# A change to a kernel

A Trainium2 kernel in raw Bass. Each change is traced through the code before it is run; then its result is given, and at the end why.

## The inputs

From the reference program:

~~~python
kernel_name = 'mk_gps_d1_gnn_r32_751fc2'
~~~

The reference program's inputs, by name, type and shape:

~~~text
x: float32 [3125, 256]
src: int32 [50000]
dst: int32 [50000]
edge_weight: float32 [50000]
L0_gnn_weight: float32 [64, 256]
L0_gnn_gamma: float32 [256]
L0_gnn_beta: float32 [256]
L0_mix_ln1_g: float32 [256]
L0_mix_ln1_b: float32 [256]
L0_mix_Wx: float32 [256, 256]
L0_mix_bx: float32 [256]
L0_mix_Wq: float32 [32, 4]
L0_mix_Wk: float32 [32, 4]
L0_mix_Wv: float32 [32, 32]
L0_mix_Wo: float32 [256, 256]
L0_mix_bo: float32 [256]
L0_mix_ln2_g: float32 [256]
L0_mix_ln2_b: float32 [256]
L0_mix_W1: float32 [256, 1024]
L0_mix_b1: float32 [1024]
L0_mix_W2: float32 [1024, 256]
L0_mix_b2: float32 [256]
L0_ffn_W_gat: float32 [256, 16]
L0_ffn_att_src: float32 [4, 4]
L0_ffn_att_dst: float32 [4, 4]
L0_ffn_b_gat: float32 [16]
L0_ffn_ln_gamma: float32 [16]
L0_ffn_ln_beta: float32 [16]
L0_ffn_W1: float32 [4, 256, 512]
L0_ffn_b1: float32 [4, 512]
L0_ffn_W2: float32 [4, 512, 256]
L0_ffn_b2: float32 [4, 256]
L0_ffn_edge_index: int32 [2, 32768]
~~~

## The kernel

This version passes the check below. Parts that the changes do not touch are left out, as marked.

~~~python
from contextlib import ExitStack
import concourse.bass as bass
from concourse import mybir
from concourse.alu_op_type import AluOpType as ALU
ACT = mybir.ActivationFunctionType
AX = mybir.AxisListType
F32, F16, I32, U32 = mybir.dt.float32, mybir.dt.float16, mybir.dt.int32, mybir.dt.uint32
ds = bass.ds
P = 128
N, D = 3125, 256
T = 25
LAST = N - (T - 1) * P
NP = T * P
# ... lines 14 to 21 left out
E2, C2 = 32768, 256
# ... lines 23 to 28 left out
NE, FE = 4, 512
# ... lines 30 to 33 left out
PART = 5
PARTS_N = T // PART
HALF = 3 * PART
GROUPS = T // 4
RING, LEAD = 6, 6
# ... lines 39 to 46 stand in the diff
LOADS = ["x", "src", "dst", "edge_weight", "L0_gnn_weight", "L0_gnn_gamma", "L0_gnn_beta", "L0_mix_ln1_g",
         "L0_mix_ln1_b", "L0_mix_Wx", "L0_mix_bx", "L0_mix_Wq", "L0_mix_Wk", "L0_mix_Wv", "L0_mix_Wo",
         "L0_mix_bo", "L0_mix_ln2_g", "L0_mix_ln2_b", "L0_mix_W1", "L0_mix_b1", "L0_mix_W2", "L0_mix_b2",
         "L0_ffn_W_gat", "L0_ffn_att_src", "L0_ffn_att_dst", "L0_ffn_b_gat", "L0_ffn_ln_gamma",
         "L0_ffn_ln_beta", "L0_ffn_W1", "L0_ffn_b1", "L0_ffn_W2", "L0_ffn_b2", "L0_ffn_edge_index"]
class Chain:
    def __init__(self, eng, sem):
        self.eng, self.sem, self.n = eng, sem, 0
    def __call__(self, ins):
        ins.then_inc(self.sem, 1)
        self.n = self.n + 1
        self.eng.wait_ge(self.sem, self.n)
    def go(self, ins):
        ins.then_inc(self.sem, 1)
        self.n = self.n + 1
    def join(self):
        self.eng.wait_ge(self.sem, self.n)
    def apart(self, count, at_once, step):
        with self.eng.Fori(0, count // at_once) as i:
            for q in range(at_once):
                step(i * at_once + q).then_inc(self.sem, 1)
        self.n = self.n + count
        self.join()
    def loop(self, count, per, body):
        base = self.n
        with self.eng.Fori(0, count) as i:
# ... lines 73 to 78 left out
def columns_at(at):
    first = max(0, min(STEPS, at - COLUMNS_AT))
    return range(C2 * first // STEPS, C2 * min(STEPS, max(0, at + 1 - COLUMNS_AT)) // STEPS)
def columns_of(first, last):
    return range(C2 * first // SHARES, C2 * last // SHARES)
def tiles_in_pairs(eng, work):
    with eng.Fori(0, T // 2) as i:
# ... lines 86 to 88 left out
def tiles_ahead(eng, ahead, work):
    ahead(0, 0)
    with eng.Fori(0, T // 2) as i:
# ... lines 92 to 112 left out
def build(nc, A, out):
    with ExitStack() as ctx:
        def sb(name, shape, dt=F32):
            return ctx.enter_context(nc.sbuf_tensor(name, shape, dt))
        def sem(name):
            return ctx.enter_context(nc.semaphore(name))
        X = sb("X", [P, T, D])
        XN = sb("XN", [P, T, D])
        RQ = sb("RQ", [P, 8208])
        RR = sb("RR", [P, 11264])
        RT = sb("RT", [P, 6400])
        def cut(region, start, *shape):
            size = 1
            for s in shape:
                size *= s
            v = region[:, start:start + size]
            if len(shape) == 2:
                return v.rearrange("p (a b) -> p a b", a=shape[0])
            if len(shape) == 3:
                return v.rearrange("p (a b c) -> p a b c", a=shape[0], b=shape[1])
            return v
        xn_flat = XN[:, :, :].rearrange("p t d -> p (t d)")
# ... lines 135 to 139 left out
        at = C1 * T // 2
# ... lines 141 to 148 left out
        AG = XN[:, :, :]
# ... lines 150 to 165 left out
        G = cut(RR, 0, C2, ROW2)
# ... lines 167 to 179 left out
        tmp_s = RT[:, 0:13 * C1]
        stat = cut(RT, 0, 3, D)
        ring_s = [cut(RT, 768 + D * b, D) for b in range(2)]
        lhs = [cut(RT, 5376 + P // 2 * s, P // 2).bitcast(F16) for s in range(RING)]
        rhs = [cut(RR, 10240 + C2 * s, C2).bitcast(F16) for s in range(4)]
        rhs += [cut(RT, 5760 + C2 * s, C2).bitcast(F16) for s in range(RING - 4)]
        ROWS = [cut(RT, D * s, D) for s in range(16)]
        SW = [cut(RT, 4096 + P * r, P) for r in range(8)]
        H2T = [cut(RT, 1280 + 1024 * b, KT, 512) for b in range(2)]
        W2s = cut(RT, 3328, FM, D)
        EHID = [cut(RT, 16 * ROW2 + 2048 * b, EM, 512) for b in range(2)]
        crows = cut(RT, 16 * ROW2 + 4096, GH, P)
        weight = cut(RT, 4992, GH, P)
# ... lines 193 to 195 left out
        ident = sb("ident", [P, P])
        tri = sb("tri", [P, P])
        low = sb("low", [P, P])
        ones = sb("ones", [P, P])
# ... lines 200 to 213 left out
        Wo, WH = sb("Wo", [P, KT, D]), sb("WH", [P, KT, D])
        Wc, bc = sb("Wc", [P, KT, QKVN]), sb("bc", [P, QKVN])
        Wg = sb("Wg", [P, KT, ROW2])
# ... lines 217 to 223 stand in the diff
        DG = cut(RS, 3 * P, GH, P)
        HT = cut(RS, 7 * P, T, ROW2)
        DG2 = cut(RS, 7 * P + T * ROW2, GH, P)
# ... lines 227 to 240 left out
        gates = sb("gates", [P, T, NE])
        rank = sb("rank", [P, T, NE])
        gstat = sb("gstat", [P, T, 2])
        y_ring = [ring_n[0][:, :], ring_n[1][:, :]] + [r[:, :, :].rearrange("p a b -> p (a b)") for r in ring_t]
# ... lines 245 to 251 stand in the diff
        recs = nc.dram_tensor("recs", [P * CH, 4], F32, kind="Internal").ap()
        table2 = nc.dram_tensor("table2", [NP, ROW2], F32, kind="Internal").ap()
        corr = nc.dram_tensor("corr", [NP + P, ROW2], F32, kind="Internal").ap()
        firsts = nc.dram_tensor("firsts", [P * C2 + NP, GH], F32, kind="Internal").ap()
        sums2 = nc.dram_tensor("sums2", [P * C2, ROW2], F32, kind="Internal").ap()
        y_dram = nc.dram_tensor("y_dram", [NE, NP, D], F32, kind="Internal").ap()
        (consts, padded, x_in, src_padded, src_in, dst_in, weight_in, recs_filled, edges2_in, recs_zeroed, bd_zeroed, weights_in, signs,
         vec_step, stats_ready, root_ready, cnt_ready, pre_ready, pos1_ready, wxt_ready, wxt_out, wc_ready,
         wc_out, hh_ready, xr_ready, tp_done, t_out, proj_done, proj_out, sup_ready, mlp_in, recs_back,
         kmax_in, kmax_out, exp_go, exp_done, kv_done, kv_out, qc_ready, qt_done, qt_out, at_done, at_out,
# ... lines 262 to 268 stand in the diff
                "vec_step stats_ready root_ready cnt_ready pre_ready pos1_ready wxt_ready wxt_out wc_ready "
                "wc_out hh_ready xr_ready tp_done t_out proj_done proj_out sup_ready mlp_in recs_back "
                "kmax_in kmax_out exp_go exp_done kv_done kv_out qc_ready qt_done qt_out at_done at_out "
# ... lines 272 to 282 stand in the diff
        N_CONSTS = 11
        col = lambda v, k: v.rearrange("(k p) -> p k", k=k)
        weights = [(g1[:, :], col(A["L0_mix_ln1_g"], KT)), (b1[:, :], col(A["L0_mix_ln1_b"], KT)),
# ... lines 286 to 306 left out
        for r in range(4):
            for c in range(4):
# ... lines 309 to 317 stand in the diff
        def _(sp):
            for b in range(2):
                sp.sem_inc(sup_out[b], 16)
            for s in range(4):
                sp.sem_inc(y_out[s], 16)
# ... lines 323 to 331 left out
            sp.dma_start(recs.rearrange("(p c) f -> p (c f)", p=P), RT[:, 0:CH * 4]).then_inc(recs_zeroed, 16)
            sp.dma_start(firsts[0:P * C2, :].rearrange("(p c) f -> p (c f)", p=P), RT[:, 0:C2 * GH]).then_inc(recs_zeroed, 16)
            x = A["x"]
            sp.dma_start(X[:, 0:T - 1, :], x[0:(T - 1) * P, :].rearrange("(t p) d -> p t d", p=P)).then_inc(x_in, 16)
            sp.dma_start(X[0:LAST, T - 1, :], x[(T - 1) * P:N, :]).then_inc(x_in, 16)
# ... lines 337 to 343 left out
            sp.wait_ge(corr_blank, 2)
            sp.dma_start(corr.rearrange("(p t) f -> p (t f)", p=P), blank.rearrange("p t f -> p (t f)")).then_inc(corr_zeroed, 16)
            sp.wait_ge(corr_zeroed, 16)
# ... lines 347 to 352 left out
            sp.dma_start(dedge[1:P, 0:1], DSTS[0:P - 1, C2 - 1:C2]).then_inc(edge_in, 16)
            sp.dma_start(nedge[0:P - 1, 0:1], DSTS[1:P, 0:1]).then_inc(edge_in, 16)
# ... lines 355 to 362 stand in the diff
                        sp.wait_ge(eo_out, g * 8 + (2 + 2 * e + h + 1))
                        sp.dma_start(y_dram[e, ds((4 * g + 2 * h) * P, 2 * P), :].rearrange("(t p) d -> p t d", p=P),
                                     y_ring[(2 * e + h) % 4].rearrange("p (t d) -> p t d", t=2)).then_inc(y_out[(2 * e + h) % 4], 16)
# ... lines 366 to 386 stand in the diff
                    sp.dma_start(out[g * 512:(g + 1) * 512, :].rearrange("(t p) d -> p t d", p=P),
                                 X[:, 4 * g:4 * g + 4, :]).then_inc(out_done, 16)
                else:
                    sp.dma_start(out[(T - 1) * P:N, :], X[0:LAST, T - 1, :]).then_inc(out_done, 16)
            sp.wait_ge(out_done, 16 * (GROUPS + 1))
        @block.gpsimd
        def _(gp):
# ... lines 394 to 396 left out
            gp.memset(RT[:, 0:CH * 4], 0.0).then_inc(padded, 1)
            gp.memset(X[:, T - 1, :], 0.0).then_inc(padded, 1)
# ... lines 399 to 407 left out
            gp.memset(ones[:, :], 1.0).then_inc(consts, 1)
# ... lines 409 to 412 left out
            gp.memset(blank, 0.0).then_inc(corr_blank, 1)
            gp.wait_ge(corr_blank, 1)
            gp.memset(blank[:, :, 0:GH], -BIG).then_inc(corr_blank, 1)
# ... lines 416 to 431 left out
            for c in range(C1):
                h, turn = c // BATCH % 2, c // (2 * BATCH)
                for piece, (first, last) in enumerate(STARTS):
                    if c == first:
                        gp.wait_ge(pos1_ready, piece + 1)
# ... lines 437 to 443 left out
            for j in range(CH):
                if j >= 16:
# ... lines 446 to 455 stand in the diff
                h, turn = c // BATCH2 % 2, c // (2 * BATCH2)
                if c % BATCH2 == 0 and turn:
                    gp.wait_ge(rows2_in[h], 16 * BATCH2 * turn)
                gp.indirect_dma_start(G[:, c, :], None, table2, at_index(SRCSI, c)).then_inc(rows2_in[h], 16)
            gp.wait_ge(sums_out, 16 * len(PIECES))
            gp.wait_ge(ends_ready, 1)
            for t in range(T):
                if t == 16:
                    gp.wait_ge(corr_ready, 1)
                    gp.indirect_dma_start(corr, at_index(corri, 0), crow, None).then_inc(corr_out, 16)
                gp.indirect_dma_start(nodes[:, t, :], None, sums2, at_index(endi, t)).then_inc(nodes_in, 16)
        @block.scalar
        def _(act):
# ... lines 469 to 474 left out
            act.sem_inc(eo_out, 2)
# ... lines 476 to 485 left out
            for k in range(KT):
                act.activation(WxT[:, k, :], B[k][:, 0:D], ACT.Copy).then_inc(wxt_out, 1)
            act.wait_ge(weights_in, 16 * len(weights))
            def place(t, b):
                act.wait_ge(tp_done, t + 1)
                act.activation(ring_n[b][:, 0:D], XN[:, t, :], ACT.Copy).then_inc(xr_ready, 1)
            def turned(t, b):
                act.wait_ge(tp_done, 2 + t + 1)
                act.wait_ge(proj_done, t + 1)
                act.activation(ring_t[b][:, 0:2, :].rearrange("p k n -> p (k n)"), B[b][:, 0:D], ACT.Copy).then_inc(t_out, 1)
# ... lines 496 to 498 left out
            tiles_ahead(act, place, turned)
# ... lines 500 to 504 left out
            def place_q(t, b):
                act.wait_ge(qt_done, t + 1)
                act.activation(ring_n[b][:, 0:QN], QKV[:, t, 0:QN], ACT.Copy).then_inc(qc_ready, 1)
            def turned_q(t, b):
                act.wait_ge(qt_done, 2 + t + 1)
                act.wait_ge(at_done, t + 1)
                act.activation(ring_t[b][0:QN, 0, :], B[b][0:QN, 0:P], ACT.Copy).then_inc(qt_out, 1)
# ... lines 512 to 529 left out
            act.activation(POSI[:, :], REC[:, 0:CH, 0], ACT.Copy).then_inc(chunks_ready, 1)
            def weigh(j):
                act.wait_ge(pick_ready, j // BUNCH + 1)
                act.activation(SW[j % 8], of_chunk[j // BUNCH % 2][:, :, j % BUNCH], ACT.Copy,
# ... lines 534 to 541 left out
            parts = [(n, AG[:, PART * n:PART * n + PART, :], SQ[:, PART * n:PART * n + PART, :]) for n in range(PARTS_N)]
# ... lines 543 to 547 left out
            for n, ag, sq in parts:
                act.wait_ge(bn_go, 3 + PARTS_N + n + 1)
                act.activation(ag, ag, ACT.Tanh).then_inc(act_bn, 1)
            root(4, rstd[:, 0:HALF], mv[:, 0:HALF, 1])
            def turned3(t, b):
                act.wait_ge(tp3_done, 2 + t + 1)
                act.wait_ge(h_done, t + 1)
                act.activation(ring_t[b][:, 0:2, :].rearrange("p k n -> p (k n)"), B[b][:, 0:D], ACT.Copy).then_inc(t3_out, 1)
                act.activation(X2T[:, :, ds(t * P, P)], B[b][:, 0:D].rearrange("p (k n) -> p k n", k=KT), ACT.Copy).then_inc(t3_out, 1)
# ... lines 557 to 560 left out
            def gelus(g, e, tiles):
                act.wait_ge(eo_done, (8 * g + 2 * e + 2) if tiles == 4 or e < 2 else 8 * GROUPS + 3 + e)
# ... lines 563 to 565 left out
                                   bias=eb1[:, e, m:m + 1], scale=1.0).then_inc(ehid_out, 1)
            def emit(g, e, tiles):
                for h in range(2 if tiles == 4 else 1):
# ... lines 569 to 584 stand in the diff
                act.dma_start(sums2.rearrange("(p c) f -> p c f", p=P)[:, first:last, :], G[:, first:last, :]).then_inc(sums_out, 16)
            def piece(k):
                act.wait_ge(esc_go, k + 1)
                width = PIECES[k][1] - PIECES[k][0]
                act.activation(drop[:, 0:width, :], drop[:, 0:width, :], ACT.Exp).then_inc(esc_done, 1)
                if k:
                    piece_out(k - 1)
            moe(0, 4)
# ... lines 593 to 603 stand in the diff
                act.wait_ge(node_go, merge + 1)
                act.activation(nexp, nexp, ACT.Exp).then_inc(node_done, 1)
            root(6, gstat[:, :, 1], gstat[:, :, 1])
            act.wait_ge(gate_go, 1)
            act.activation(rank[:, :, :], gates[:, :, :], ACT.Exp).then_inc(gate_done, 1)
            act.wait_ge(gates_ready, 1)
            for i, g in enumerate(ORDER):
                width = 4 * P if g < GROUPS else P
                act.wait_ge(gt_done, i + 1)
                if i >= 2:
                    act.wait_ge(gb_done, i - 1)
                act.activation(gT[i % 2][:, 0:width], B[i % 2][0:NE, 0:width], ACT.Copy).then_inc(gt_out, 1)
# ... lines 616 to 622 stand in the diff
            mm, tr = nc.tensor.matmul, nc.tensor.transpose
            pe.sem_inc(tp_done, 2)
            pe.sem_inc(proj_done, 2)
# ... lines 626 to 636 left out
            def prefix(k, keys):
                pe.wait_ge(cnt_ready, k)
                mm(B[7][:, 0:keys], tri[:, :], cnts[:, 0, 0:keys], start=True, stop=True)
                mm(B[7][:, 64:64 + keys], ones[:, :], cnts[:, 0, 0:keys], start=True, stop=True).then_inc(pre_ready, 1)
            prefix(1, T)
            pe.wait_ge(weights_in, 16 * len(weights))
            for k in range(KT):
                for m in range(KT):
                    last = tr(B[k][:, P * m:P * m + P], Wx[:, m, P * k:P * k + P], ident[:, :])
            last.then_inc(wxt_ready, 1)
            pe.wait_ge(wxt_out, 2)
            for m in range(KT):
                for k in range(KT):
                    mm(B[2 + m][:, 0:QKVN], WxT[:, k, P * m:P * m + P], BD[:, k, :], start=(k == 0), stop=(k == KT - 1))
            pe.wait_ge(signs, 1)
            for k in range(KT):
                last = mm(B[4][:, 0:QKVN], bxb[:, k, :], BD[:, k, :], start=(k == 0), stop=(k == KT - 1))
            last.then_inc(wc_ready, 1)
            pe.wait_ge(wc_out, 3)
            def turn(t, b):
# ... lines 657 to 659 left out
                for k in range(4):
                    last = tr(B[b][:, P * k:P * k + P], ring_n[b][:, P * k:P * k + P], ident[:, :])
                last.then_inc(tp_done, 1)
            def project(t, b):
                pe.wait_ge(t_out, 6 + 3 * t + 3)
                pe.wait_ge(proj_out, t + 1)
                for k in range(KT):
                    mm(B[2 + b][:, 0:D], ring_t[b][:, k, :], WH[:, k, :], start=(k == 0), stop=(k == KT - 1))
                for k in range(KT):
                    last = mm(B[4 + b][:, 0:QKVN], ring_t[b][:, 2 + k, :], Wc[:, k, :], start=(k == 0), stop=(k == KT - 1))
# ... lines 670 to 672 left out
            tr(B[6][0:QN, 0:P], small[:, 0:QN], ident[:, :]).then_inc(kmax_out, 1)
            pe.wait_ge(kmax_in, 2)
            mm(B[7][:, 128:128 + QN], ones[0:QN, :], small[0:QN, 64:64 + QN], start=True, stop=True).then_inc(kmax_out, 1)
# ... lines 676 to 690 left out
            def turn_q(t, b):
                pe.wait_ge(qc_ready, t + 1)
                pe.wait_ge(qt_out, t + 1)
                tr(B[b][0:QN, 0:P], ring_n[b][:, 0:QN], ident[:, :]).then_inc(qt_done, 1)
            def attend(t, b):
                pe.wait_ge(qt_out, 2 + t + 1)
                pe.wait_ge(at_out, t + 1)
                mm(B[2 + b][:, 0:D], ring_t[b][0:QN, 0, :], stat[0:QN, 1, :], start=True, stop=True).then_inc(at_done, 1)
# ... lines 699 to 737 left out
            def histogram(b):
                pe.wait_ge(hist_ready, b + 1)
                for q in range(BUNCH):
                    mm(B[5][:, 0:T], of_place[b % 2][:, :, q], of_tile[b % 2][:, :, q], start=(b == 0 and q == 0),
                       stop=(BUNCH * b + q == C2 - 1), skip_group_check=True).then_inc(hist_used, 1)
            for j in range(CH):
# ... lines 744 to 747 left out
                mm(B[j // 2 % 4][:, 0:D], SW[j % 8], ROWS[j % 16], start=(j % 2 == 0), stop=(j % 2 == 1)).then_inc(seg_done, 1)
                n, at = pass_at(j)
                if at == PREFIX_AT:
                    prefix(2 + n, BASE)
                columns(n, columns_at(at - 1))
# ... lines 753 to 758 left out
            for t in range(7):
                mm(B[4][:, 0:D], ones[:, :], AG[:, t, :], start=(t == 0), stop=False)
            pe.wait_ge(bn_go, 2)
            for t in (0, 1, 2, 3, 8):
                last = mm(B[4][:, 0:D], ones[:, :], SQ[:, t, :], start=False, stop=(t == 8))
            last.then_inc(bn_done, 1)
            for t in range(HALF):
                if t % PART == 0:
                    pe.wait_ge(act_bn, t // PART + 1)
                mm(B[5][:, 0:D], ones[:, :], SQ[:, t, :], start=(t == 0), stop=False)
            pe.wait_ge(bn_go, 3 + PARTS_N)
            for t in range(HALF, HALF + PART):
                mm(B[5][:, 0:D], ones[:, :], SQ[:, t, :], start=False, stop=False)
            mm(B[5][:, 0:D], ones[0:LAST, :], SQ[0:LAST, T - 1, :], start=False, stop=True).then_inc(bn_done, 1)
            def turn3(t, b):
                pe.wait_ge(n3_ready, t + 1)
                pe.wait_ge(t3_out, 2 * t + 2)
                for k in range(KT):
                    last = tr(B[b][:, P * k:P * k + P], ring_n[b][:, P * k:P * k + P], ident[:, :])
                last.then_inc(tp3_done, 1)
            def project3(t, b):
                pe.wait_ge(t3_out, 4 + 2 * t + 2)
                pe.wait_ge(h_out, t + 1)
                for k in range(KT):
# ... lines 783 to 790 stand in the diff
                for m in range(EM):
                    pe.wait_ge(ehid_out, 16 * g + 4 * e + m + 1)
                    for k in range(KT):
                        last = mm(B[2 + m % 2][:, 0:n], EW1[:, e, k, P * m:P * m + P],
                                  X2T[:, k, g * 512:g * 512 + n], start=(k == 0), stop=(k == KT - 1))
                    last.then_inc(ep_done, 1)
            def second(g, e, tiles):
                pe.wait_ge(ehid_out, 2 + 16 * g + 4 * e + 4)
                for h in range(2 if tiles == 4 else 1):
                    n, b = (2 * e + h, h) if tiles == 4 else (e, e % 2)
                    pe.wait_ge(eo_out, 8 * g + n + 1)
                    for j in range(2 if tiles == 4 else 1):
                        for k in range(EM):
                            last = mm(B[4 + b][:, D * j:D * j + D], EHID[e % 2][:, k, P * (2 * h + j):P * (2 * h + j) + P],
                                      EW2[:, e, k, :], start=(k == 0), stop=(k == EM - 1))
                    last.then_inc(eo_done, 1)
            def moe(g, tiles):
                first(g, 0, tiles)
                for e in range(NE):
# ... lines 810 to 816 stand in the diff
            mm(B[6][:, :], ones[:, :], DG.rearrange("p a b -> p (a b)"), start=True, stop=True).then_inc(carry_done, 1)
            pe.wait_ge(carry_go, 3)
            mm(B[7][:, :], ones[:, :], DG2.rearrange("p a b -> p (a b)"), start=True, stop=True).then_inc(carry_done, 1)
            pe.wait_ge(carry_go, 5)
            for h in range(GH):
                last = mm(B[1][:, 5 * h:5 * h + 5], weight[:, h, :], small[:, 32 + 5 * h:37 + 5 * h], start=True, stop=True)
            last.then_inc(carry_done, 1)
            pe.wait_ge(gates_ready, 1)
            def turn_gates(i):
                g = ORDER[i]
                if i >= 2:
                    pe.wait_ge(gt_out, i - 1)
                for j in range(4 if g < GROUPS else 1):
                    last = tr(B[i % 2][0:NE, P * j:P * j + P], gates[:, 4 * g + j, :], ident[:, :])
# ... lines 831 to 833 left out
            for i, g in enumerate(ORDER):
                if i < GROUPS:
                    turn_gates(i + 1)
# ... lines 837 to 850 stand in the diff
            v = Chain(ve, vec_step)
            ts, tt, stt, cp = ve.tensor_scalar, ve.tensor_tensor, ve.scalar_tensor_tensor, ve.tensor_copy
# ... lines 853 to 857 left out
            ve.sem_inc(h_out, 2)
            ve.wait_ge(consts, N_CONSTS)
            v(ts(ident[:, :], iota_f[:, :], rowid[:, 0:1], None, ALU.is_equal))
# ... lines 861 to 875 left out
            for first, last in STARTS:
# ... lines 877 to 879 left out
                for key in range(T):
                    if first:
                        v.go(ts(is_key[:, key, :], K16[:, first:last], float(key), 0.0, ALU.is_equal, ALU.add, accum_out=count[:, key:key + 1]))
                    else:
                        v.go(ts(is_key[:, key, :], K16[:, first:last], float(key), None, ALU.is_equal))
            v.join()
            def cumulate(piece):
                first, last, is_key, upto_here, flat, flat_upto = piece
                v(scan(flat_upto, flat, zero.to_broadcast([P, T * (last - first)]), 0.0, ALU.add, ALU.max))
            def before_key(piece):
                first, last, is_key, upto_here, flat, flat_upto = piece
                v.go(ve.memset(at_end[:, 0:1], 0.0))
# ... lines 892 to 897 left out
            v(stt(REC[:, 0:C1, 1], blk, -float(P), lo, ALU.mult, ALU.add))
# ... lines 899 to 907 left out
            for piece in pieces:
# ... lines 909 to 917 left out
                for keys in (range(13), range(13, T)):
# ... lines 919 to 922 left out
                    while left > 1:
                        keep = (left + 1) // 2
# ... lines 925 to 1024 left out
            stt(stat[0:QN, 0, :], B[6][0:QN, 0:D], small[0:QN, 128:129], hmask[:, :], ALU.mult, ALU.mult).then_inc(kv_out, 1)
# ... lines 1026 to 1072 left out
            def ranks(n):
# ... lines 1074 to 1085 left out
                for keys in (range(8), range(8, BASE)):
# ... lines 1087 to 1093 left out
                    while left > 2:
                        keep = (left + 1) // 2
# ... lines 1096 to 1126 left out
            def mlp_added(g, b, tiles, ahead):
# ... lines 1128 to 1130 left out
                for j in range(tiles):
                    t = 4 * g + j
                    tt(X[:, t, :], X[:, t, :], XN[:, t, :], ALU.add).then_inc(fx_added, 1)
                for j in range(tiles):
                    t = 4 * g + j
                    ve.wait_ge(fx_added, t + 1)
                    tt(X[:, t, :], X[:, t, :], rowv[:, 1, :], ALU.add).then_inc(bias_added, 1)
                for j in range(tiles):
# ... lines 1139 to 1143 left out
                    tt(X[:, t, :], X[:, t, :], B[4 + j % 2][:, 0:D], ALU.add).then_inc(op_added, 1)
# ... lines 1145 to 1213 left out
            def add(pair, at_block):
                ve.wait_ge(seg_done, 2 * pair + 2)
                ve.wait_ge(seg_added, pair + 4)
                place = AG[:, ds(at_block, 1), :].rearrange("p a d -> p (a d)")
                tt(place, place, B[pair % 4][:, 0:D], ALU.add).then_inc(seg_added, 1)
# ... lines 1219 to 1224 left out
            for j in range(CH):
# ... lines 1226 to 1234 left out
                n, at = pass_at(j)
# ... lines 1236 to 1266 left out
            ve.wait_ge(act_bn, PARTS_N)
            upper = SQ[:, HALF:HALF + PART - 1, :]
            tt(upper, upper, SQ[:, HALF + PART:T - 1, :], ALU.add).then_inc(bn_go, 1)
            ve.wait_ge(act_bn, PARTS_N + 1)
# ... lines 1271 to 1275 left out
            def add_part(n):
                ag, x1 = parts[n][1:]
                ve.wait_ge(act_bn, PARTS_N + 1 + n + 1)
                v(tt(x1, x1, ag, ALU.add))
            def spread_of(t):
                v.go(ve.bn_stats(st6[:, t, :], X[:, t, :]))
            for n in range(HALF // PART):
                add_part(n)
                for t in range(PART * n, PART * n + PART):
# ... lines 1285 to 1288 left out
            def second_half():
                for n in range(HALF // PART, PARTS_N):
                    add_part(n)
                    yield
                    for t in range(PART * n, PART * n + PART):
# ... lines 1294 to 1298 left out
            def center3(t, b):
                ve.wait_ge(tp3_done, t + 1)
                ts(ring_n[b][:, 0:D], X[:, t, :], mv[:, t, 0:1], rstd[:, ds(t, 1)],
                   ALU.subtract, ALU.mult).then_inc(n3_ready, 1)
            def h_read(t, b):
                ve.wait_ge(h_done, 2 + t + 1)
                cp(HT[:, t, :], B[2 + b][:, 0:ROW2]).then_inc(h_out, 1)
# ... lines 1306 to 1314 left out
                    center3(t + 2, t % 2)
                h_read(t, t % 2)
# ... lines 1317 to 1323 stand in the diff
            v(ts(goes_on, first_, -1.0, 1.0, ALU.mult, ALU.add))
            v(ts(DG[:, 0, :], ident[:, :], DSTS[:, 0:1], None, ALU.mult))
            ts(DG[:, 1, :], ident[:, :], DSTS[:, C2 - 1:C2], None, ALU.mult).then_inc(carry_go, 1)
            ve.wait_ge(carry_done, 1)
            v(stt(M2, B[6][:, 0:P], DSTS[:, C2 - 1:C2], tri[:, :], ALU.is_equal, ALU.mult))
            v(stt(MADD, B[6][:, P:2 * P], DSTS[:, 0:1], low[:, :], ALU.is_equal, ALU.mult))
# ... lines 1330 to 1336 left out
            v(ts(spare, rowid[:, :], float(NP), None, ALU.add))
# ... lines 1338 to 1342 left out
            v(tt(loop, HT[:, :, 0:GH], HT[:, :, GH:2 * GH], ALU.add))
            v(stt(loop, loop, 0.2, loop, ALU.mult, ALU.max))
            ve.wait_ge(head_in, 16)
            ve.wait_ge(begin_in, 16)
            v(ve.memset(begin[:, 0:1, :], 0.0))
            for k, (c0, c1) in enumerate(PIECES):
# ... lines 1349 to 1352 left out
                if k:
                    v(cp(small[:, 4:8], ad[:, c0 - PIECES[k - 1][0] - 1, :]))
                else:
                    v(cp(small[:, 4:8], head[:, GH:2 * GH]))
                for h in range(GH):
                    v.go(scan(ad[:, 0:w, h], goes_on[:, here], begin[:, here, h], small[:, 4 + h:5 + h], ALU.mult, ALU.add))
                v.join()
                v(tt(own[:, 0:w, :], G[:, here, 0:GH], ad[:, 0:w, :], ALU.add))
                v(stt(esc[:, 0:w, :], own[:, 0:w, :], 0.2, own[:, 0:w, :], ALU.mult, ALU.max))
                for h in range(GH):
                    v.go(scan(G[:, here, h], bar[:, here], esc[:, 0:w, h], (G[:, c0 - 1, h:h + 1] if k else -BIG), ALU.add, ALU.max))
                v.join()
                some_bar = bar[:, here].unsqueeze(2).to_broadcast([P, w, GH])
                if k:
                    v(tt(drop[:, 0:w, 0:GH], G[:, c0 - 1:c1 - 1, 0:GH], some_bar, ALU.add))
                else:
                    v(ve.memset(drop[:, 0:1, 0:GH], -BIG))
                    v(tt(drop[:, 1:w, 0:GH], G[:, c0:c1 - 1, 0:GH], bar[:, c0 + 1:c1].unsqueeze(2).to_broadcast([P, w - 1, GH]), ALU.add))
                v(tt(drop[:, 0:w, 0:GH], drop[:, 0:w, 0:GH], G[:, here, 0:GH], ALU.subtract))
                tt(drop[:, 0:w, GH:2 * GH], esc[:, 0:w, :], G[:, here, 0:GH], ALU.subtract).then_inc(esc_go, 1)
                ve.wait_ge(esc_done, k + 1)
# ... lines 1374 to 1381 left out
                ve.sem_inc(sums_ready, 1)
            def edge_rows(diag, edge):
# ... lines 1384 to 1386 left out
                ve.sem_inc(carry_go, 1)
# ... lines 1388 to 1392 left out
            ve.wait_ge(carry_done, 2)
# ... lines 1394 to 1396 left out
            ve.wait_ge(carry_done, 3)
# ... lines 1398 to 1400 left out
            ve.sem_inc(carry_go, 1)
            ve.wait_ge(esc_done, len(PIECES) + 1)
            tt(weight, weight, M2.unsqueeze(1).to_broadcast([P, GH, P]), ALU.mult).then_inc(carry_go, 1)
            ve.wait_ge(carry_done, 4)
            v.go(cp(crow[:, GH:2 * GH].unsqueeze(2), by_five(B[1][:, 0:SUMS])[:, :, 0:1]))
            v(cp(crow[:, 2 * GH:ROW2].rearrange("p (h e) -> p h e", e=NE), by_five(B[1][:, 0:SUMS])[:, :, 1:NE + 1]))
            ve.sem_inc(corr_ready, 1)
# ... lines 1408 to 1410 left out
            def shares_of(k, a, b):
# ... lines 1412 to 1414 left out
                ve.sem_inc(node_go, 1)
                ve.wait_ge(node_done, k)
# ... lines 1417 to 1419 left out
            ve.wait_ge(corr_in, 16)
# ... lines 1421 to 1443 left out
            v(red(gstat[:, :, 0], nodes2, AX.X, ALU.add))
# ... lines 1445 to 1447 left out
            v(red(gstat[:, :, 1], nodes3, AX.X, ALU.add))
# ... lines 1449 to 1456 left out
            v(red(gates[:, :, :], nodes2.rearrange("p t (h e) -> p t e h", e=NE), AX.X, ALU.add))
            v(ts(gates[:, :, :], gates[:, :, :], 1.0 / GH, None, ALU.mult))
            for e in range(NE):
                me = gates[:, :, e:e + 1]
                if e:
                    v(tt(nodes3[:, :, 0:e], gates[:, :, 0:e], me.to_broadcast([P, T, e]), ALU.is_ge))
                v(ve.memset(nodes3[:, :, e:e + 1], 0.0))
                if e + 1 < NE:
                    v(tt(nodes3[:, :, e + 1:NE], gates[:, :, e + 1:NE], me.to_broadcast([P, T, NE - 1 - e]), ALU.is_gt))
                v(red(nodes3[:, :, 4 + e], nodes3[:, :, 0:NE], AX.X, ALU.add))
            v(ts(nodes3[:, :, 4:8], nodes3[:, :, 4:8], 1.5, None, ALU.is_lt))
            v(red(gstat[:, :, 0], gates[:, :, :], AX.X, ALU.max))
            tt(gates[:, :, :], gates[:, :, :], gstat[:, :, 0:1].to_broadcast([P, T, NE]), ALU.subtract).then_inc(gate_go, 1)
            ve.wait_ge(gate_done, 1)
            v(tt(gates[:, :, :], rank[:, :, :], nodes3[:, :, 4:8], ALU.mult))
            v(red(gstat[:, :, 0], gates[:, :, :], AX.X, ALU.add))
            v(cp(small[:, 0:T], gstat[:, :, 0]))
            v(ve.reciprocal(small[:, 0:T], small[:, 0:T]))
# ... lines 1475 to 1486 stand in the diff
                    tiles = X[:, 4 * g + 2 * k:min(T, 4 * g + 2 * k + 2), :].rearrange("p t d -> p (t d)")
                    v.go(tt(tiles, tiles, B[2 + 2 * (i % 2) + k][:, 0:(2 * D if g < GROUPS else D)], ALU.add))
# ... lines 1489 to 1491 left out
def kernel(**inputs):
# ... lines 1493 to 1504 left out
    return r.results[0]["out_0"]
~~~

## The check

Each version is built for the chip and then run in the instruction-level simulator with its race detector on. The run must end, and the outputs must be finite and agree with the reference within bounds. A version can fail by a data race, a semaphore race, a deadlock, NaN or inf, wrong values, a read of memory that it has not written, or a refusal by the build. The simulator fills memory that was never written with NaN and refuses most reads of bytes that still belong to an earlier tile. The race detector takes semaphore waits and drains, with what follows from them, as order. Queue order serves between TensorE's matmuls and transposes, except in the row-tile case below; on another engine it does not order a compute instruction's write after an earlier compute instruction's read, whatever the distance. It also counts as data races, when nothing orders them, two engines on one PSUM bank and 32-partition quadrant, reads included; two matmuls from different row tiles of one tiling mode into one bank and quadrant; and two Pool instructions in which different Q7 cores both read or both write the same 16 partitions, the cores being counted from each operand's start partition. A wait on an engine's compute instruction covers its earlier compute instructions. Most reads of SBUF or PSUM bytes last written under another tensor's name are refused, padding included.

## Change 1, to the kernel above

~~~diff
--- before.py
+++ after.py
@@ -39,8 +39,9 @@
 PASS_AT, PREFIX_AT, COLUMNS_AT, STEPS = (None, 0, 200), 10, 32, 160
 COUNT_AT = PASS_AT[2] + COLUMNS_AT + STEPS + 4
 BUNCH = 8
-PIECES = ((0, 48), (48, 96), (96, 144), (144, 192), (192, 208), (208, 240), (240, 256))
-ORDER = (2, 3, 4, 0, 1, 5, 6)
+PIECES = ((0, 48), (48, 96), (96, 144), (144, 192), (192, 224), (224, 240), (240, 256))
+ORDER = (5, 2, 3, 4, 0, 1, 6)
+KEPT = GROUPS - 1
 SHARES = 48 * GROUPS
 BIG = 1.0e30
 ROUND = 12582912.0
@@ -217,7 +218,7 @@
         attn_w = sb("attn_w", [P, 5, GH * NE])
         RS = sb("RS", [P, 2048])
         REC = cut(RS, 0, CH + 16, 4)
-        diag = [cut(xn_flat, NE * 4 * D + 8 * P * b, 2, 4 * P).rearrange("p e (t n) -> p e t n", t=4) for b in range(2)]
+        diag = [cut(xn_flat, NP + 512 * (GROUPS - 1) + 2 * P * b, 2, P) for b in range(2)]
         gT = [RS[0:NE, 512 * b:512 * b + 512] for b in range(2)]
         M2 = cut(RS, 0, P)
         MADD = cut(RS, P, P)
@@ -245,7 +246,12 @@
         y_of = lambda region, start, tiles: region[:, start:start + NE * tiles * D].rearrange(
             "p (e t d) -> p e t d", e=NE, t=tiles)
         Y = [y_of(RR, 1600, 4), y_of(RR, 1600 + NE * 4 * D, 4), y_of(RQ, 0, 4), y_of(RQ, NE * 4 * D, 4),
-             y_of(xn_flat, 0, 4), y_of(RT, 0, 4), y_of(RT, NE * 4 * D, 1)]
+             y_of(RT, 0, 4)]
+        def results(g, e):
+            if g < KEPT:
+                return Y[g][:, e, :, :]
+            at, tiles = (0, 4) if g < GROUPS else (512 * (GROUPS - 2), 1)
+            return cut(xn_flat, at + NP * (e // 2) + tiles * D * (e % 2), tiles, D)
         B = [ctx.enter_context(nc.psum_tensor(f"bank{i}", [P, 512], F32)) for i in range(8)]
         which = B[4][:, :].bitcast(F16).rearrange("p (k c) -> p k c", c=BUNCH)
         table1 = nc.dram_tensor("table1", [NP, D], F32, kind="Internal").ap()
@@ -262,7 +268,7 @@
          n2_ready, tp2_done, t2_out, hp_done, hid_out, op_done, fx_added, bias_added, op_added, perm_ready, perm_used, place_ready, pick_ready, hist_ready, hist_used,
          sorted2_ready, edge_in, idx2_ready, ends_ready, begins_ready, begin_out, begin_in, chunks_ready, sw_ready, seg_done,
          seg_added, bn_go, bn_done, act_bn, experts_in, n3_ready, tp3_done, t3_out, h_done, h_out,
-         tab2_ready, tab2_out, carry_go, carry_done, esc_go, esc_done, sums_ready, sums_out, head_in, corr_blank, corr_zeroed, corr_ready, corr_out, corr_in, node_go, node_done,
+         tab2_out, carry_go, carry_done, esc_go, esc_done, sums_ready, sums_out, head_in, corr_blank, corr_zeroed, corr_ready, corr_out, corr_in, node_go, node_done,
          nodes_in, gate_go, gate_done, ep_done, ehid_out, eo_done, eo_out, gates_ready, gt_done, gt_out, diag_ready, gb_done, gb_added, combined, out_done) = (
             sem(n) for n in (
                 "consts padded x_in src_padded src_in dst_in weight_in recs_filled edges2_in recs_zeroed bd_zeroed weights_in signs "
@@ -272,11 +278,11 @@
                 "n2_ready tp2_done t2_out hp_done hid_out op_done fx_added bias_added op_added perm_ready perm_used place_ready pick_ready hist_ready hist_used "
                 "sorted2_ready edge_in idx2_ready ends_ready begins_ready begin_out begin_in chunks_ready sw_ready seg_done "
                 "seg_added bn_go bn_done act_bn experts_in n3_ready tp3_done t3_out h_done h_out "
-                "tab2_ready tab2_out carry_go carry_done esc_go esc_done sums_ready sums_out head_in corr_blank corr_zeroed corr_ready corr_out corr_in node_go node_done "
+                "tab2_out carry_go carry_done esc_go esc_done sums_ready sums_out head_in corr_blank corr_zeroed corr_ready corr_out corr_in node_go node_done "
                 "nodes_in gate_go gate_done ep_done ehid_out eo_done eo_out gates_ready gt_done gt_out diag_ready gb_done gb_added combined out_done").split())
         sup_out = [sem(f"sup_out{b}") for b in range(2)]
         y_out = [sem(f"y_out{i}") for i in range(4)]
-        y_in = [sem(f"y_in{g}") for g in range(GROUPS + 1)]
+        y_in = [sem(f"y_in{g}") for g in range(KEPT)]
         scattered = [sem(f"scattered{h}") for h in range(2)]
         slot = [sem(f"slot{i}") for i in range(16)]
         rows2_in = [sem(f"rows2_in{h}") for h in range(2)]
@@ -309,9 +315,8 @@
                 weights.append((WH[64 * (r % 2):64 * (r % 2) + 64, r // 2, 64 * c:64 * c + 64],
                                 A["L0_gnn_weight"][:, 64 * PARTS[r][c]:64 * PARTS[r][c] + 64]))
         def load_y(eng, g):
-            tiles = 4 if g < GROUPS else 1
             for e in range(NE):
-                eng.dma_start(Y[g][:, e, :, :], y_dram[e, g * 512:g * 512 + tiles * P, :].rearrange(
+                eng.dma_start(results(g, e), y_dram[e, g * 512:(g + 1) * 512, :].rearrange(
                     "(t p) d -> p t d", p=P)).then_inc(y_in[g], 16)
         block = ctx.enter_context(nc.Block())
         @block.sync
@@ -355,8 +360,10 @@
             sp.wait_ge(seg_added, 4 + CH // 2)
             sp.dma_start(EW1, A["L0_ffn_W1"].rearrange("e (k p) n -> p e k n", p=P)).then_inc(experts_in, 16)
             sp.dma_start(EW2, A["L0_ffn_W2"].rearrange("e (k p) n -> p e k n", p=P)).then_inc(experts_in, 16)
-            sp.wait_ge(tab2_ready, 1)
-            sp.dma_start(table2.rearrange("(t p) f -> p t f", p=P), HT).then_inc(tab2_out, 16)
+            for n in range(PARTS_N):
+                sp.wait_ge(h_out, 2 + PART * n + PART)
+                sp.dma_start(table2.rearrange("(t p) f -> p t f", p=P)[:, PART * n:PART * n + PART, :],
+                             HT[:, PART * n:PART * n + PART, :]).then_inc(tab2_out, 16)
             def store_y(g):
                 for e in range(NE):
                     for h in range(2):
@@ -366,21 +373,21 @@
             store_y(0)
             sp.wait_ge(begin_out, 16 * T)
             sp.dma_start(begin, firsts[0:P * C2, :].rearrange("(p c) f -> p c f", p=P)).then_inc(begin_in, 16)
-            with sp.Fori(1, GROUPS) as g:
+            with sp.Fori(1, KEPT) as g:
                 store_y(g)
-            for e in range(NE):
-                sp.wait_ge(eo_out, 2 + 8 * GROUPS + e + 1)
-                sp.dma_start(y_dram[e, (T - 1) * P:NP, :], y_ring[e][:, 0:D]).then_inc(y_out[e], 16)
+            last = len(PIECES) - 1
+            sp.wait_ge(sums_ready, last + 1)
+            sp.dma_start(sums2.rearrange("(p c) f -> p c f", p=P)[:, PIECES[last][0]:C2, :], G[:, PIECES[last][0]:C2, :]).then_inc(sums_out, 16)
             for s in range(4):
-                sp.wait_ge(y_out[s], 16 + 16 * (2 * GROUPS + 1))
+                sp.wait_ge(y_out[s], 16 + 16 * 2 * KEPT)
+            sp.wait_ge(eo_out, 2 + 8 * GROUPS + NE)
             for g in (2, 3, 4):
                 load_y(sp, g)
             sp.wait_ge(sums_out, 16 * len(PIECES))
             load_y(sp, 0)
             sp.wait_ge(corr_out, 16)
             sp.dma_start(carried, corr[0:NP, :].rearrange("(t p) f -> p t f", p=P)).then_inc(corr_in, 16)
-            for g in (1, 5, 6):
-                load_y(sp, g)
+            load_y(sp, 1)
             for i, g in enumerate(ORDER):
                 sp.wait_ge(combined, i + 1)
                 if g < GROUPS:
@@ -446,10 +453,10 @@
                     gp.wait_ge(seg_done, j - 15)
                 gp.indirect_dma_start(ROWS[j % 16], None, table1, at_index(POSI, j)).then_inc(slot[j % 16], 16)
             gp.wait_ge(begins_ready, 1)
-            gp.wait_ge(tab2_ready, 1)
             for t in range(T):
+                gp.wait_ge(h_out, 2 + t + 1)
                 gp.indirect_dma_start(firsts, at_index(begini, t), HT[:, t, GH:2 * GH], None).then_inc(begin_out, 16)
-            gp.wait_ge(tab2_out, 16)
+            gp.wait_ge(tab2_out, 16 * PARTS_N)
             gp.wait_ge(idx2_ready, 1)
             gp.indirect_dma_start(head, None, table2, at_index(headi, 0)).then_inc(head_in, 16)
             for c in range(C2):
@@ -569,16 +576,20 @@
                     n, place, b = (2 * e + h, (2 * e + h) % 4, h) if tiles == 4 else (e, e, e % 2)
                     width = 2 * D if tiles == 4 else D
                     act.wait_ge(eo_done, 4 + 8 * g + n + 1)
-                    act.wait_ge(y_out[place], 16 + 32 * g + (16 * (e // 2) if tiles == 4 else 0))
-                    act.activation(y_ring[place][:, 0:width], B[4 + b][:, 0:width], ACT.Copy).then_inc(eo_out, 1)
-            def moe(g, tiles, between=None):
+                    if g < KEPT:
+                        act.wait_ge(y_out[place], 16 + 32 * g + 16 * (e // 2))
+                        keep = y_ring[place][:, 0:width]
+                    else:
+                        keep = results(g, e)[:, 2 * h:2 * h + width // D, :].rearrange("p t d -> p (t d)")
+                    act.activation(keep, B[4 + b][:, 0:width], ACT.Copy).then_inc(eo_out, 1)
+            def moe(g, tiles, between={}):
                 gelus(g, 0, tiles)
                 for e in range(NE):
                     if e + 1 < NE:
                         gelus(g, e + 1, tiles)
                     emit(g, e, tiles)
-                    if between and e == 1:
-                        between()
+                    if e in between:
+                        piece(between[e])
             def piece_out(k):
                 first, last = PIECES[k]
                 act.wait_ge(sums_ready, k + 1)
@@ -593,11 +604,8 @@
             for g in range(1, GROUPS - 1):
                 moe(g, 4)
                 piece(g - 1)
-            moe(GROUPS - 1, 4, lambda: piece(GROUPS - 2))
-            piece(GROUPS - 1)
+            moe(GROUPS - 1, 4, {1: 4, 2: 5, 3: 6})
             moe(GROUPS, 1)
-            piece(GROUPS)
-            piece_out(GROUPS)
             act.wait_ge(carry_go, 4)
             act.activation(weight, weight, ACT.Exp, scale=-1.0).then_inc(esc_done, 1)
             for merge in range(2):
@@ -616,7 +624,7 @@
                 if i == 0:
                     act.wait_ge(eo_done, 4 + 8 * GROUPS + NE)
                 for j in range(0, 4 if g < GROUPS else 1, 2):
-                    act.activation(diag[i % 2][:, 0, j, :], ident[:, :], ACT.Copy,
+                    act.activation(diag[i % 2][:, j // 2, :], ident[:, :], ACT.Copy,
                                    scale=gates[:, 4 * g + j, 3:4]).then_inc(diag_ready, 1)
         @block.tensor
         def _(pe):
@@ -783,8 +791,6 @@
                     last = mm(B[2 + b][:, 0:ROW2], ring_t[b][:, k, :], Wg[:, k, :], start=(k == 0), stop=(k == KT - 1))
                 last.then_inc(h_done, 1)
             tiles_ahead(pe, turn3, project3)
-            pe.wait_ge(carry_go, 1)
-            mm(B[6][:, 0:2 * P], ones[:, :], DG[:, 0:2, :].rearrange("p a b -> p (a b)"), start=True, stop=True).then_inc(carry_done, 1)
             pe.wait_ge(experts_in, 32)
             def first(g, e, tiles):
                 n = P * tiles
@@ -810,7 +816,10 @@
                     if e + 1 < NE:
                         first(g, e + 1, tiles)
                     second(g, e, tiles)
-            for g in range(GROUPS):
+            moe(0, 4)
+            pe.wait_ge(carry_go, 1)
+            mm(B[6][:, 0:2 * P], ones[:, :], DG[:, 0:2, :].rearrange("p a b -> p (a b)"), start=True, stop=True).then_inc(carry_done, 1)
+            for g in range(1, GROUPS):
                 moe(g, 4)
             moe(GROUPS, 1)
             pe.wait_ge(carry_go, 2)
@@ -837,14 +846,17 @@
                 pe.wait_ge(gt_out, i + 1)
                 if i >= 2:
                     pe.wait_ge(gb_added, i - 1)
-                pe.wait_ge(y_in[g], 16 * NE)
+                if g < KEPT:
+                    pe.wait_ge(y_in[g], 16 * NE)
+                else:
+                    pe.wait_ge(eo_out, 2 + 8 * GROUPS + NE)
                 for j in range(4 if g < GROUPS else 1):
                     o = B[2 + 2 * (i % 2) + j // 2][:, D * (j % 2):D * (j % 2) + D]
                     last = mm(o, gT[i % 2][:, P * j:P * j + P], eb2[:, :], start=True, stop=(j % 2 == 1))
                     if j % 2 == 0:
                         diags = diags + 1
                         pe.wait_ge(diag_ready, diags)
-                        last = mm(o, diag[i % 2][:, 0, j, :], Y[g][:, 3, j, :], start=False, stop=True)
+                        last = mm(o, diag[i % 2][:, j // 2, :], results(g, 3)[:, j, :], start=False, stop=True)
                 last.then_inc(gb_done, 1)
         @block.vector
         def _(ve):
@@ -1317,7 +1329,6 @@
             ve.wait_ge(h_out, 2 + T)
             small_w = lambda i: attn_w[:, i, :].unsqueeze(1).to_broadcast([P, T, GH * NE])
             by_head = lambda a: a.rearrange("p t (h e) -> p t h e", e=NE)
-            ve.sem_inc(tab2_ready, 1)
             ve.wait_ge(edge_in, 32)
             v(tt(first_[:, 1:C2], DSTS[:, 1:C2], DSTS[:, 0:C2 - 1], ALU.not_equal))
             v(ve.memset(first_[:, 0:1], 0.0))
@@ -1475,12 +1486,15 @@
             v(tt(gates[:, :, :], gates[:, :, :], small[:, 0:T].unsqueeze(2).to_broadcast([P, T, NE]), ALU.mult))
             ve.sem_inc(gates_ready, 1)
             for i, g in enumerate(ORDER):
-                ve.wait_ge(y_in[g], 16 * NE)
+                if g < KEPT:
+                    ve.wait_ge(y_in[g], 16 * NE)
+                else:
+                    ve.wait_ge(eo_out, 2 + 8 * GROUPS + NE)
                 for e in range(NE):
                     for j in range(4 if g < GROUPS else 1):
                         t = 4 * g + j
                         if e < 3 or j % 2 == 1:
-                            v.go(stt(X[:, t, :], Y[g][:, e, j, :], gates[:, t, e:e + 1], X[:, t, :], ALU.mult, ALU.add))
+                            v.go(stt(X[:, t, :], results(g, e)[:, j, :], gates[:, t, e:e + 1], X[:, t, :], ALU.mult, ALU.add))
                     v.join()
                 ve.wait_ge(gb_done, i + 1)
                 for k in range(2 if g < GROUPS else 1):
~~~

### Trace

Step 1. The hunks, in order.
- PIECES becomes widths 48, 48, 48, 48, 32, 16, 16. ORDER starts with 5. KEPT = GROUPS - 1 = 5.
- `diag` becomes two [P, 2, P] views of XN.
- Y loses two entries, Y[4] moves to RT, and `results(g, e)` places groups 5 and 6 in XN.
- `tab2_ready` goes from both lists; `y_in` shrinks to 5.
- `load_y` uses `results` and four tiles.
- SP: table2 goes out in five DMAs gated by h_out; stores stop at group 4; SP stores the last sums2 piece; the loads of groups 5 and 6 go.
- Pool: firsts scatters are gated per tile by h_out; tab2_out is awaited at 80.
- ACT: `emit` writes XN directly for g >= 5; pieces 4, 5, 6 run inside moe(5); diag is indexed by j // 2.
- PE: the first carry matmul into B[6] moves after moe(0); the combine gate for groups 5 and 6 becomes eo_out.
- VE: the tab2_ready increment goes; the combine gate and operands change.

Step 2. Constants. T = 25, so GROUPS = 6, NP = 3200, PARTS_N = 5. DG feeds a 512-column matmul, so GH = 4. `crow[:, 2 * GH:ROW2]` as (h e) gives ROW2 = 8 + 16 = 24.

Step 3. Do the new XN views fit and stay disjoint? results(5, e) covers floats 0..1024, 1024..2048, 3200..4224 and 4224..5248. results(6, e) covers 2048..2304, 2304..2560, 5248..5504 and 5504..5760. diag starts at 3200 + 2560 = 5760 and covers 5760..6016 and 6016..6272. XN holds 6400 floats per partition, so all ten ranges fit without overlap.

Step 4. Who still reads those bytes? X2T's definition is left out; its two halves of NP columns, and the NP stride in `results`, fit XN as column k * 3200 + 128 t. On that reading results(5) lies over groups 0 to 3, results(6) over group 4, diag over k = 1 of group 5. ACT writes results(5, 0) only after `act.wait_ge(eo_done, 4 + 8 * g + n + 1)` at g = 5. PE runs its matmuls in program order, so first(0) to first(4) are complete there. For diag, `act.wait_ge(eo_done, 4 + 8 * GROUPS + NE)` covers group 6 as well. No X2T column is overwritten before its last read.

Step 5. Operand shapes in `emit`. For g = 5, `results(g, e)[:, 2 * h:2 * h + 2, :]` flattens to 512 contiguous floats against B[4 + b][:, 0:512]. For g = 6 it is one tile of 256 with h = 0. ACT reading PSUM and writing fp32 SBUF is legal.

Step 6. y_out counts. Each slot starts at 16 and gains 32 per stored group. At g = 0, e = 2 the wait is 32; at g = 4, e = 3 it is 16 + 128 + 16 = 160. SP's final wait is 16 + 16 * 2 * 5 = 176, exactly groups 0 to 4, since store_y(0) plus `sp.Fori(1, KEPT)` gives five groups. Groups 5 and 6 wait on no slot, so nothing hangs there.

Step 7. eo_out ends at 2 + 48 + 4 = 54, and the three new waits ask for `2 + 8 * GROUPS + NE` = 54. Only ACT adds to it, and its queue is FIFO. VE and PE reads of results(5, ..) and results(6, ..) are therefore after the writes. On PE the same wait covers the gelu reads of B[2], B[3] and the emit reads of B[4], B[5] before the combine matmuls reuse those banks.

Step 8. Pieces. ACT runs piece 0 after moe(1), 1 after moe(2), 2 after moe(3), 3 after moe(4), then `{1: 4, 2: 5, 3: 6}`. piece(k) calls piece_out(k - 1), so ACT stores pieces 0 to 5 and SP stores 6 after `sp.wait_ge(sums_ready, last + 1)`. That makes seven DMAs, matching `16 * len(PIECES)` = 112. esc_done reaches 7, then 8 with the weight Exp, as `len(PIECES) + 1` asks. The greatest width stays 48, so the scratch is no wider. VE's rows2_in waits are left out; old and new edges are all multiples of 16.

Step 9. Is there a cycle through the moved carry matmul? VE stops at `ve.wait_ge(carry_done, 1)` until PE finishes moe(0). PE's moe(0) needs ehid_out and eo_out from ACT; ACT's moe(0) needs y_out, which SP's store_y(0) supplies. SP waits h_out up to 27 first, and VE provided those before carry_go. ACT's first piece comes only after moe(1), by which time PE has passed the carry matmul. Pieces 4 to 6 stall ACT on VE, but VE needs only Pool gathers, `begin_in` and earlier esc_done. No cycle closes. B[6] is not written by `first` (banks 2, 3) or `second` (banks 4, 5).

Step 10. tab2_ready removal. SP at n = 0 waits h_out 7, at n = 4 waits 27; h_read increments on the completion of tile t's copy, from a base of 2. Pool waits 3 for t = 0 and 27 for t = 24. `gp.wait_ge(tab2_out, 16 * PARTS_N)` asks for all 80, the full count of five DMAs, so a partial landing cannot meet it. The table2 gathers still cannot start before all tiles were copied, so G's bytes are written no earlier than before.

Step 11. Y[4] in RT 0..4096 is now loaded before corr_out; previously RT was loaded after it. EHID spans 384..4480. Can EHID still be read? `sp.wait_ge(eo_out, 2 + 8 * GROUPS + NE)` follows every second matmul. crows starts at 384 + 4096 = 4480 and weight at 4992, both above 4096. RT 0..384, below EHID, may have a left-out use; piece scratch such as drop (48 * 8 = 384) would be dead after sums_ready 7, which SP has waited for. If crow or corri sat there, the load would race. The printed lines do not settle it.

Step 12. RQ loads for groups 2 and 3 also come after eo_out 54, so expert weights held there have been read. `load_y(sp, 0)` still follows sums_out 112, and group 1 still follows corr_out. y_in indices 0 to 4 match KEPT, and each gets 64.

Step 13. diag and combine. ACT writes diag[i % 2] entries 0 and 1 for j = 0, 2; PE reads `j // 2` alike. Group 6 uses entry 0 only. The gb_done wait for i >= 2 precedes both gT and diag reuse. ORDER holds each group once with 6 last; `out` rows 2560..3072 for g = 5 are within 3125.

Step 14. Forecast. Counts, banks and XN ranges close on printed lines. The riskiest new access is the early load of Y[4] into RT, closed for EHID by `sp.wait_ge(eo_out, 2 + 8 * GROUPS + NE)` and for piece scratch by the sums_ready wait; a data race over RT 0..384 remains the main doubt. A pass is expected.

Verdict before the run: it passes the check (chance of passing: 76 in 100).

### Result

The version failed with a data race.

~~~text
PsumBankConflict: PSUM bank conflict (core 0): PE WRITE(bank3) and the earlier DVE READ(bank3) both use PSUM bank 3, partitions 0-31, and nothing orders them: the earlier instruction is DVE instruction #3055 and engine PE is only synchronized with DVE instructions through #3054.
Prior Instruction I-20675 : DVE TensorCopy wait:S[h_done]>=26 out=[dt.float32@RS_set+1448:[[2048, 128], [1, 24]]] in=[dt.float32@bank3_set:[[512, 128], [1, 24]]]  update:S[h_out]++1
Current Instruction I-11207 :  PE Matmult wait:S[ehid_out]>=2 out=[dt.float32@bank3_set:[[512, 128], [1, 512]]] in=[dt.float32@XN_set:[[6400, 128], [1, 512]], dt.float32@RQ_set+128:[[8208, 128], [1, 128]]] start_tensor_calc=True stop_tensor_calc=False tile_size=(128, 128) tile_position=(0, 0) 
~~~

## Trying a fix

The message sets PE's write of bank 3 in `first(0, 0, 4)`, at `ehid_out` 2, against DVE's read of bank 3. That read waits `h_done` 26 = 2 + 23 + 1, so it is `h_read` of tile 23. PE's last `h_out` wait, in `project3` at t = 24, asks for 25 and covers reads only through tile 22. Tile 23 in `B[3]` and tile 24 in `B[2]` stay uncovered. Formerly `pe.wait_ge(carry_go, 1)` stood before `moe(0, 4)`, and VE raises it after `ve.wait_ge(h_out, 2 + T)`. Moving that wait behind `moe(0, 4)` removed the order. PE must wait for both last reads before its first expert matmul. Waiting `h_out` 27 there covers both banks and leaves the carry matmul where the change put it.

~~~diff
--- before.py
+++ after.py
@@ -792,4 +792,5 @@
                 last.then_inc(h_done, 1)
             tiles_ahead(pe, turn3, project3)
+            pe.wait_ge(h_out, 2 + T)
             pe.wait_ge(experts_in, 32)
             def first(g, e, tiles):
~~~

`h_out` starts at 2 and gains one per tile, so 27 is reached exactly when tile 24 has been read; both banks are then free. Those reads need only matmuls that PE has already issued, so no cycle forms. The wait also covers VE's earlier reads of `B[4]` and `B[5]`. The remaining doubt is a second fault hidden behind this one, chiefly the earlier load of `Y[4]` over any left-out names in RT. A pass is likelier. Chance of passing: 80 in 100.

The patched version passed the check.

The run confirms that `pe.wait_ge(h_out, 2 + T)` removes the reported conflict; it was not run on a chip. The patch cures the fault and adds no more order than needed, since the first write to `B[2]` already requires tile 24's read. The wait could equally stand directly before `moe(0, 4)`. No hunk was tested alone.

## Why change 1 failed

The deciding rule is in the PSUM page of the Trainium skill: two engines on one bank and quadrant must be ordered, whatever bytes they touch. Before the change, the carry matmul's wait supplied that order for banks 2 and 3 as a side effect. The experts_in wait cannot, since SP issues those loads on seg_added. A chip is exposed to `PSUM_COLLISION`, or to h overwritten before its copy; not run.

The trace in hindsight. Step 9 passed over the fault. It followed the moved block only for a cycle and for B[6], noting that B[6] "is not written by `first` (banks 2, 3)". It did not ask who last read banks 2 and 3, nor what else the moved `pe.wait_ge(carry_go, 1)` had ordered. Step 7 checked reuse of these banks only at the combine.

Step 10 counted h_out for SP and Pool, but not for PE. Step 11's main doubt, a race over RT 0..384, sat in lines that the repair does not change; the patched version keeps them and the check reported nothing there. Step 14's claim that banks close on printed lines was false.

To carry over. When a wait moves later on an engine, list the accesses of other engines that it ordered before the instructions now ahead of it, PSUM reads included. For each that conflicts with one of those instructions, see that a remaining wait, or what follows from one, still orders it. Where a pipeline over several buffers ends there, recount that wait at the last trips, base increment included.
